# A change to a kernel

A Trainium2 kernel in raw Bass. Each change is traced through the code before it is run; then its result is given, and at the end why.

## The inputs

From the reference program:

~~~python
kernel_name = 'mk_adj_ffn_d1_adj_r2_1a37ab'
_drawn_inputs = setup_inputs
def setup_inputs(seed: int=0):
    np.random.seed(seed)
    _w = jnp.asarray
    def _rec_inputs():
        import jax
        import jax.numpy as jnp
        _gk = jax.random.key(seed)
        x = -0.0002422 + 1 * jax.random.normal(jax.random.fold_in(_gk, 1), (128, 128, 128), jnp.float32)
        _a = jax.random.bernoulli(jax.random.fold_in(_gk, 2), 0.125, (128, 128, 128))
        _a = jnp.logical_or(_a, jnp.swapaxes(_a, -1, -2))
        _a = jnp.logical_or(_a, jnp.eye(128, dtype=bool))
        adj = _a.astype(jnp.int32)
        return (x, adj)
    x, adj = _rec_inputs()
    def _L0_gnn_setup():
        import jax, jax.numpy as jnp
        import numpy as np
        NEG_INF = -9000000000000000.0
        LEAKY_SLOPE = 0.2
        key = jax.random.key(seed)
        k1, k2, k3, k4, k5, k6 = jax.random.split(key, 6)
        B, N, D = (256, 200, 128)
        hidden = jax.random.normal(k1, (B, N, D), dtype=jnp.float32)
        adj = jax.random.randint(k2, (B, N, N), 0, 5, dtype=jnp.int32)
        a0 = jax.random.normal(k3, (D,), dtype=jnp.float32)
        a1 = jax.random.normal(k4, (D,), dtype=jnp.float32)
        a2 = jax.random.normal(k5, (D,), dtype=jnp.float32)
        a3 = jax.random.normal(k6, (D,), dtype=jnp.float32)
        return {'hidden': hidden, 'adj': adj, 'a0': a0, 'a1': a1, 'a2': a2, 'a3': a3}
    _L0_gnn_all = _L0_gnn_setup()
    _L0_gnn_in = {k: v for k, v in _L0_gnn_all.items() if k in ('a0', 'a1', 'a2', 'a3')}
    del _L0_gnn_all
    def _L0_ffn_setup():
        import jax, jax.numpy as jnp
        import numpy as np
        D_MODEL = 128
        N_EXPERTS = 16
        HIDDEN = 256
        SCALE = 0.02
        key = jax.random.key(seed)
        ks = jax.random.split(key, 5)
        x = jax.random.normal(ks[0], (4, 4096, D_MODEL), dtype=jnp.float32)
        gate_w = jax.random.normal(ks[1], (D_MODEL, N_EXPERTS), dtype=jnp.float32) * SCALE
        gate_b = jnp.zeros((N_EXPERTS,), dtype=jnp.float32)
        w1 = jax.random.normal(ks[2], (N_EXPERTS, D_MODEL, HIDDEN), dtype=jnp.float32) * SCALE
        w2 = jax.random.normal(ks[3], (N_EXPERTS, D_MODEL, HIDDEN), dtype=jnp.float32) * SCALE
        w3 = jax.random.normal(ks[4], (N_EXPERTS, HIDDEN, D_MODEL), dtype=jnp.float32) * SCALE
        return {'x': x, 'gate_w': gate_w, 'gate_b': gate_b, 'w1': w1, 'w2': w2, 'w3': w3}
    _L0_ffn_all = _L0_ffn_setup()
    _L0_ffn_in = {k: v for k, v in _L0_ffn_all.items() if k in ('gate_w', 'gate_b', 'w1', 'w2', 'w3')}
    del _L0_ffn_all
    return {'x': x, 'adj': adj, 'L0_gnn_a0': _L0_gnn_in['a0'], 'L0_gnn_a1': _L0_gnn_in['a1'], 'L0_gnn_a2': _L0_gnn_in['a2'], 'L0_gnn_a3': _L0_gnn_in['a3'], 'L0_ffn_gate_w': _L0_ffn_in['gate_w'], 'L0_ffn_gate_b': _L0_ffn_in['gate_b'], 'L0_ffn_w1': _L0_ffn_in['w1'], 'L0_ffn_w2': _L0_ffn_in['w2'], 'L0_ffn_w3': _L0_ffn_in['w3']}
def setup_inputs(seed=0):
    import zlib
    import numpy as np
    out = dict(_drawn_inputs(seed))
    spreads = {'L0_ffn_gate_b': (0.0, 0.8)}
    factors = {'L0_ffn_gate_w': 8.0, 'L0_ffn_w1': 8.0, 'L0_ffn_w2': 8.0, 'L0_ffn_w3': 8.0}
    for name, (base, spread) in spreads.items():
        noise = np.random.default_rng([zlib.crc32(name.encode()), seed]).standard_normal(out[name].shape)
        drawn = base * np.exp(spread * noise) if base else spread * noise
        out[name] = jnp.asarray(drawn.astype(out[name].dtype))
    for name, factor in factors.items():
        out[name] = (out[name] * factor).astype(out[name].dtype)
    return out
~~~

## The kernel

This version passes the check below. Parts that the changes do not touch are left out, as marked.

~~~python
import concourse.bass as bass
from concourse import mybir
from contextlib import ExitStack
def gnn_then_moe(nc: bass.Bass, x, adj, a0, a1, a2, a3, gate_w, gate_b, w1, w2, w3, out):
    f32, bf16, i32, u32, u16 = (mybir.dt.float32, mybir.dt.bfloat16, mybir.dt.int32, mybir.dt.uint32,
                                mybir.dt.uint16)
    ALU, ACT, AX = mybir.AluOpType, mybir.ActivationFunctionType, mybir.AxisListType.X
    ds = bass.ds
    P = 128
    B, N, D = x.shape
    E, _, H = w1.shape
    K = 4
    T = 4
    G = B // T
    C = T * D
    TOP = 2
    EPS = 1e-5
    SLOPE = 0.2
    NEG_INF = -9e15
    TOKENS = B * N
    HC = H // P
    ROW = D + 6
    ROW2 = ROW + D
    RSTD, SHIFT, G0, SLOT1, G1, DEST = range(D, ROW)
    GATE = [G0, G1]
    W2 = 2 * P
    EW = 2 * H + HC * D
    UNIT = 1024
    AREA = 18 * UNIT
    IDLE = AREA - 3 * W2
    ROWS1, ROWS2 = E * AREA, E // 2 * AREA
    TILES = TOKENS // W2 + E
    NOWHERE = 1 << 26
    HB, SB, XQ = 3, 4, 6
    first_list = nc.dram_tensor("first_list", (ROWS1, ROW), f32, kind="Internal").ap()
    second_list = nc.dram_tensor("second_list", (ROWS2, ROW2), f32, kind="Internal").ap()
# ... lines 37 to 40 left out
    with ctx:
        def sb(name, shape, dt=f32):
            return ctx.enter_context(nc.sbuf_tensor(name, shape, dt))
        def pb(name, shape, dt=f32):
            return ctx.enter_context(nc.psum_tensor(name, shape, dt))
        def sem(name):
            return ctx.enter_context(nc.semaphore(name))
        X = sb("X", [P, XQ, C])
        wts = sb("wts", [P, E * EW])
        ident = sb("ident", [P, P])
        S = 8
        late = sb("late", [P, max((2 * K + 6) * C, S * EW)])
        hTa = late[:, 0:K * C].rearrange("p (k c) -> p k c", k=K)
        score = late[:, K * C:(K + 1) * C]
        prob = late[:, (K + 1) * C:(K + 3) * C].rearrange("p (q c) -> p q c", q=2)
        adjt = late[:, (K + 3) * C:(K + 5) * C].bitcast(i32).rearrange("p (q c) -> p q c", q=2)
        adjb = late[:, (K + 5) * C:(K + 6) * C].bitcast(bf16)[:, 0:C]
        pen = late[:, (K + 6) * C:(2 * K + 6) * C].bitcast(bf16).rearrange("p (q k c) -> p q k c", q=2, k=K)
        identb = sb("identb", [P, P], bf16)
        stats1 = sb("stats1", [P, T, 6])
        stats2 = sb("stats2", [P, T, 6])
        mv = sb("mv", [P, 2, 2, T, 2])
        veps = sb("veps", [P, 2, 2, T])
        norm = sb("norm", [P, 2, 2, T, 2])
        minus_half = sb("minus_half", [P, 2, T])
        h = sb("h", [P, HB, C])
        hT = sb("hT", [P, C])
        acol = sb("acol", [P, K])
        probT = sb("probT", [P, C])
        negmax = sb("negmax", [P, 2, T])
        rowsum = sb("rowsum", [P, 2, T])
        rinv = sb("rinv", [P, 2, T])
        stage = sb("stage", [P, SB, T * ROW])
        x2 = sb("x2", [P, 2, C])
        x2T = sb("x2T", [P, C])
        gwt = sb("gwt", [P, E])
        gbias = sb("gbias", [P, E])
        logit = sb("logit", [P, T, E])
        best = sb("best", [P, T, 8])
        bestix = sb("bestix", [P, 2, T, 8], u32)
        eiota = sb("eiota", [P, E])
        onehot = sb("onehot", [P, 2, T, TOP * E], bf16)
        takensum = sb("takensum", [P, TOP * E])
        before = sb("before", [P, TOP * E], bf16)
        hit = sb("hit", [P, T, TOP * E])
        place = sb("place", [P, T])
        nine = sb("nine", [P, E])
        up = sb("up", [P, E])
        upr = sb("upr", [P, E])
        odd = sb("odd", [P, E])
        base = sb("base", [P, TOP * E], bf16)
        unit = sb("unit", [P, P], bf16)
        slot = sb("slot", [P, SB, T], i32)
        gap = sb("gap", [P, 2, T])
        e2 = sb("e2", [P, 2, T])
        den = sb("den", [P, T])
        dest = sb("dest", [P, B], i32)
        lower = sb("lower", [P, P], bf16)
        ones = sb("ones", [P, P], bf16)
        count = sb("count", [P, TOP, E])
        count_i = sb("count_i", [P, TOP, E], i32)
        full_i = sb("full_i", [P, TOP, E], i32)
        seq = sb("seq", [P, TOP, 2 * E])
        skip = sb("skip", [P, TOP, 2 * E])
        zeroE = sb("zeroE", [P, 2 * E])
        entry = sb("entry", [P, 2 * E])
        sign = sb("sign", [P, TOP, 2, E])
# ... lines 108 to 122 left out
        table = sb("table", [P, 2, TOP])
        table_i = sb("table_i", [1, 2, TOP, P], i32)
        padrow = sb("padrow", [P, TOP, E], i32)
        padf = sb("padf", [P, TOP, E])
        pads = sb("pads", [P, TOP, E])
        padding = sb("padding", [P, 2, ROW2])
        TURNS = 4
# ... lines 130 to 134 left out
        bank = [pb(f"bank{i}", [P, 512]) for i in range(4)]
        psS = pb("psS", [P, T, K * D])
        psT, psE, psO, psL = bank
        psG = [psS[:, 0, :], psS[:, 1, :]]
        psU = [psS[:, 2, :], psS[:, 3, :]]
        psX = [bank[0], bank[1]]
        psY = [bank[2], bank[3]]
        s_const = sem("s_const")
        s_const2 = sem("s_const2")
        s_base = sem("s_base")
        s_small = sem("s_small")
        s_x = [sem(f"s_xg{i}") for i in range(XQ)]
        s_adj = [sem(f"s_adj{i}") for i in range(2)]
        s_turn2 = sem("s_turn2")
        s_turn = sem("s_turn")
        s_w = sem("s_w")
        s_st1 = sem("s_st1")
        s_ag1 = sem("s_ag1")
        s_ve = sem("s_ve")
        s_rs = sem("s_rs")
        s_sh = sem("s_sh")
        s_h = sem("s_h")
        s_hTp = sem("s_hTp")
        s_hT = sem("s_hT")
        s_hTa = sem("s_hTa")
        s_S = sem("s_S")
        s_adjb = sem("s_adjb")
        s_pen = sem("s_pen")
        s_sel = sem("s_sel")
        s_nm = sem("s_nm")
        s_leaky = sem("s_leaky")
        s_prob = sem("s_prob")
        s_probTp = sem("s_probTp")
        s_probT = sem("s_probT")
        s_O = sem("s_O")
        s_rinv = sem("s_rinv")
        s_x1 = sem("s_x1")
        s_st2 = sem("s_st2")
        s_ag2 = sem("s_ag2")
        s_x2 = sem("s_x2")
        s_x2Tp = sem("s_x2Tp")
        s_x2T = sem("s_x2T")
        s_L = sem("s_L")
        s_logit = sem("s_logit")
        s_best = sem("s_best")
        s_bestix = sem("s_bestix")
        s_dest = sem("s_dest")
        s_oh = sem("s_oh")
        s_cum = sem("s_cum")
        s_tsum = sem("s_tsum")
        s_before = sem("s_before")
        s_hit = sem("s_hit")
        s_place = sem("s_place")
        s_gap = sem("s_gap")
        s_e2 = sem("s_e2")
        s_den = sem("s_den")
        s_g1 = sem("s_g1")
        s_g2 = sem("s_g2")
        s_slot = sem("s_slot")
        s_scat = [sem(f"s_scat{i}") for i in range(SB)]
        s_pad = sem("s_pad")
        s_count = sem("s_count")
        s_mid = sem("s_mid")
        s_padrow = sem("s_padrow")
        s_tab = sem("s_tab")
        s_tabT = sem("s_tabT")
        s_table = sem("s_table")
        s_padded = [sem(f"s_padded{r}") for r in range(TOP)]
        s_in = [sem(f"s_in{i}") for i in range(S)]
        s_we = [sem(f"s_we{i}") for i in range(S)]
        s_xn = [sem(f"s_xn{i}") for i in range(TURNS)]
        s_xTp = [sem(f"s_xTp{i}") for i in range(TURNS)]
        s_xT = [sem(f"s_xT{i}") for i in range(TURNS)]
        s_G = [sem(f"s_G{i}") for i in range(TURNS)]
        s_U = [sem(f"s_U{i}") for i in range(TURNS)]
        s_silu = [sem(f"s_silu{i}") for i in range(TURNS)]
        s_hid = [sem(f"s_hid{i}") for i in range(TURNS)]
        s_Y = [sem(f"s_Y{i}") for i in range(TURNS)]
        s_y = [sem(f"s_y{i}") for i in range(TURNS)]
        s_z = [sem(f"s_z{i}") for i in range(S)]
        CONSTS = 11
        def stage_v(p):
            return stage[:, p, :].rearrange("p (t c) -> p t c", t=T)
        def wait(eng, s, value):
            if not isinstance(value, int) or value > 0:
                eng.wait_ge(s, value)
        def wait_apart(eng, *waits):
            waits = [(s, v if isinstance(v, int) else eng.snap(v)) for s, v in waits]
            eng.wait_ge(s_const, CONSTS)
            for s, value in waits:
                wait(eng, s, value)
        LAST_LAG = 6
        def steps(body):
            for s in range(G + LAST_LAG):
                body(s, lambda lag: 0 <= s - lag < G)
        def norms(s):
            return slice(0 if s < G else 1, 2 if 0 <= s - 4 < G else 1)
        def tiles(eng, body, ahead, r, parts=()):
            first, end = r * TILES, (r + 1) * TILES
            def fixed(j):
                body(j // S, j % S, lambda d: first <= j + d < end)
            for j in range(first - ahead, first + S):
                fixed(j)
            at = first // S + 1
            for upto_turn, what in (*parts, (end // S - 1, None)):
                with eng.Fori(at, upto_turn) as n:
                    for u in range(S):
                        body(n, u, lambda d: True)
                        if what:
                            what(n, u)
# ... lines 245 to 247 left out
        def done(eng, sems, n, u, d):
            wait(eng, sems[(u + d) % TURNS], n * (S // TURNS) + (u + d) // TURNS + 1)
        block = ctx.enter_context(nc.Block())
        @block.sync
        def _(sp):
            def load_x(g):
                wait(sp, s_x1, g - XQ + 1)
                sp.dma_start(X[:, g % XQ, :].rearrange("p (t d) -> p t d", t=T),
                             x_v[:, ds(g * T, T), :]).then_inc(s_x[g % XQ], 16)
            def load_adj(g):
                wait(sp, s_adjb, g - 1)
                sp.dma_start(adjt[:, g % 2, :].rearrange("p (t d) -> p t d", t=T),
                             adj_v[:, ds(g * T, T), :]).then_inc(s_adj[g % 2], 16)
            def load_expert(e):
                sp.dma_start(wts[:, ds(e * EW, H)], w1[ds(e, 1), :, :].rearrange("e d h -> d (e h)")
                             ).then_inc(s_w, 16)
                sp.dma_start(wts[:, ds(e * EW + H, H)], w2[ds(e, 1), :, :].rearrange("e d h -> d (e h)")
                             ).then_inc(s_w, 16)
                sp.dma_start(wts[:, ds(e * EW + 2 * H, HC * D)].rearrange("p (c o) -> p c o", c=HC),
                             w3[ds(e, 1), :, :].rearrange("e (c p) o -> p (e c) o", p=P)).then_inc(s_w, 16)
# ... lines 268 to 284 left out
            def tile_row(r, j):
                return sp.value_load(table_i[0:1, 1, r, ds(j, 1)], min_val=0, max_val=(ROWS2 if r else ROWS1) - W2)
            def load_rows(r, rows, width, n, u):
                row = tile_row(r, n * S + u - r * TILES)
                sp.dma_start(xin[:, u, :, 0:width], rows[ds(row, W2), :].rearrange("(k p) c -> p k c", p=P)
                             ).then_inc(s_in[u], 16)
            def load_weights(r, n, u):
                e = sp.value_load(table_i[0:1, 0, r, ds(n * S + u - r * TILES, 1)], min_val=0, max_val=E - 1)
                sp.dma_start(we[:, u, :], wts[:, ds(e * EW, EW)]).then_inc(s_we[u], 16)
            def load_tiles(r, rows, width, first, end):
                with sp.Fori(first, end) as n:
                    for u in range(S):
                        sp.wait_ge(s_z[u], n * 32)
                        sp.sem_inc(s_turn, 1)
                        load_rows(r, rows, width, n, u)
                        load_weights(r, n, u)
            for i in range(SB):
                sp.wait_ge(s_scat[i], len(range(i, G, SB)) * T * 16)
            sp.wait_ge(s_w, 3 * E * 16)
            sp.wait_ge(s_padded[0], 16)
# ... lines 305 to 320 left out
            for u in range(S):
                sp.wait_ge(s_z[u], TOP * TILES // S * 32)
        @block.gpsimd
        def _(pool):
            nc.gpsimd.memset(ident[:, :], 0.0).then_inc(s_const2, 1)
            nc.gpsimd.memset(ones[:, :], 1.0).then_inc(s_const2, 1)
            nc.gpsimd.memset(minus_half[:, :, :], -0.5).then_inc(s_const, 1)
            nc.gpsimd.memset(before[:, :], 0.0).then_inc(s_const, 1)
            nc.gpsimd.memset(zeroE[:, :], 0.0).then_inc(s_const, 1)
            nc.gpsimd.memset(padding[:, :, :], 0.0).then_inc(s_const2, 1)
            nc.gpsimd.memset(stage[:, :, :], 0.0).then_inc(s_const, 1)
            nc.gpsimd.iota(eiota[:, :], [[1, E]], base=0, channel_multiplier=0,
                           allow_small_or_imprecise_dtypes=True).then_inc(s_const, 1)
            nc.gpsimd.iota(tileno[:, :], [[0, 1]], base=0, channel_multiplier=1,
                           allow_small_or_imprecise_dtypes=True).then_inc(s_const, 1)
            nc.gpsimd.iota(entry[:, :], [[1, 2 * E]], base=0, channel_multiplier=0,
                           allow_small_or_imprecise_dtypes=True).then_inc(s_const2, 1)
            nc.gpsimd.iota(nine[:, :], [[9, E]], base=0, channel_multiplier=0,
                           allow_small_or_imprecise_dtypes=True).then_inc(s_const2, 1)
            nc.gpsimd.iota(odd[:, :], [[0, E // 2], [1, 2]], base=0, channel_multiplier=0,
                           allow_small_or_imprecise_dtypes=True).then_inc(s_const2, 1)
            nc.gpsimd.iota(dest[:, :], [[N, B]], base=0, channel_multiplier=1).then_inc(s_const, 1)
            nc.gpsimd.memset(unit[:, :], 0.0).then_inc(s_const2, 1)
            pool.wait_ge(s_const2, 7)
            nc.gpsimd.memset(unit[0:1, :], float(UNIT)).then_inc(s_const, 1)
            nc.gpsimd.affine_select(out=ident[:, :], in_=ident[:, :], compare_op=ALU.not_equal, fill=1.0,
                                    base=0, pattern=[[-1, P]], channel_multiplier=1).then_inc(s_const, 1)
            nc.gpsimd.affine_select(out=lower[:, :], in_=ones[:, :], compare_op=ALU.is_gt, fill=0.0,
                                    base=0, pattern=[[1, P]], channel_multiplier=-1).then_inc(s_const, 1)
            nc.gpsimd.memset(padding[:, :, SLOT1:SLOT1 + 1].bitcast(i32), NOWHERE).then_inc(s_pad, 1)
            nc.gpsimd.memset(padding[:, :, DEST:DEST + 1].bitcast(i32), NOWHERE).then_inc(s_pad, 1)
            nc.gpsimd.memset(takensum[:, :], 0.0).then_inc(s_const, 1)
            def step(s, on):
                if on(5):
                    g = s - 5
                    wait(pool, s_scat[g % SB], g // SB * (T * 16))
                    pool.wait_ge(s_sh, s)
                    nc.gpsimd.tensor_copy(stage_v(g % SB)[:, :, DEST].bitcast(i32), dest[:, ds(g * T, T)]
                                          ).then_inc(s_dest, 1)
                    nc.gpsimd.tensor_copy(stage_v(g % SB)[:, :, RSTD:SHIFT + 1], norm[:, (s + 1) % 2, 1, :, :]
                                          ).then_inc(s_dest, 1)
                if s < G + 4:
                    ln, b = norms(s), s % 2
                    pool.wait_ge(s_ve, s + 1)
                    wait(pool, s_sh, s - 1)
                    wait(pool, s_h, min(s - 1, G))
                    wait(pool, s_x2, s - 5)
                    nc.gpsimd.tensor_tensor(norm[:, b, ln, :, 0], veps[:, b, ln, :], minus_half[:, ln, :],
                                            ALU.pow).then_inc(s_rs, 1)
                if on(6):
                    g = s - 6
                    pool.wait_ge(s_dest, 2 * g + 2)
                    pool.wait_ge(s_slot, g + 1)
                    pool.wait_ge(s_g2, g + 1)
                    for t in range(T):
                        pool.indirect_dma_start(
                            first_list[:, :], bass.IndirectOffsetOnAxis(ap=slot[:, g % SB, t:t + 1], axis=0),
                            stage_v(g % SB)[:, t, :], None).then_inc(s_scat[g % SB], 16)
            steps(step)
            def first_out(n, u, on):
                if on(-1):
                    done(pool, s_y, n, u, -1)
                    pool.sem_inc(s_turn2, 1)
                    u = (u - 1) % S
                    for k in range(2):
                        pool.indirect_dma_start(
                            second_list[:, :],
                            bass.IndirectOffsetOnAxis(ap=xin[:, u, k, SLOT1:SLOT1 + 1].bitcast(i32), axis=0),
                            xin[:, u, k, :], None, bounds_check=ROWS2 - 1, oob_is_err=False
                        ).then_inc(s_z[u], 16)
            def second_out(n, u, on):
                if on(-1):
                    done(pool, s_y, n, u, -1)
                    pool.sem_inc(s_turn2, 1)
                    u = (u - 1) % S
                    for k in range(2):
                        pool.indirect_dma_start(
                            out_rows[:, :],
                            bass.IndirectOffsetOnAxis(ap=xin[:, u, k, DEST:DEST + 1].bitcast(i32), axis=0),
                            xin[:, u, k, 0:D], None, bounds_check=TOKENS - 1, oob_is_err=False
                        ).then_inc(s_z[u], 16)
            tiles(pool, first_out, 0, 0)
            tiles(pool, second_out, 0, 1)
            for u in range(S):
                pool.wait_ge(s_z[u], TOP * TILES // S * 32)
        @block.scalar
        def _(act):
            act.wait_ge(s_small, 6 * 16)
            act.wait_ge(s_const, CONSTS)
            def step(s, on):
# ... lines 411 to 415 left out
                if on(6):
                    g = s - 6
                    act.wait_ge(s_gap, g + 1)
                    wait(act, s_g2, g - 1)
                    nc.scalar.activation(e2[:, g % 2, :], gap[:, g % 2, :], ACT.Exp).then_inc(s_e2, 1)
                if on(1):
                    g = s - 1
# ... lines 423 to 444 left out
                if on(0):
                    act.wait_ge(s_sh, s + 1)
                    wait(act, s_O, s - HB + 1)
                    for t in range(T):
                        last = nc.scalar.activation(h[:, s % HB, t * D:(t + 1) * D], X[:, s % XQ, t * D:(t + 1) * D],
                                                    ACT.Identity, scale=norm[:, b, 0, t, 0:1],
                                                    bias=norm[:, b, 0, t, 1:2])
                    last.then_inc(s_h, 1)
                if on(2):
                    g = s - 2
# ... lines 455 to 457 left out
                if on(4):
                    g = s - 4
                    act.wait_ge(s_sh, s + 1)
                    wait(act, s_x2Tp, g - 1)
                    for t in range(T):
                        last = nc.scalar.activation(
                            x2[:, g % 2, t * D:(t + 1) * D], stage_v(g % SB)[:, t, 0:D], ACT.Identity,
                            scale=norm[:, b, 1, t, 0:1], bias=norm[:, b, 1, t, 1:2])
                    last.then_inc(s_x2, 1)
            steps(step)
            def tile(n, u, on):
                w = u % 2
                if on(0):
                    done(act, s_hid, n, u, -2)
                    done(act, s_G, n, u, 0)
                    nc.scalar.activation(silu[:, w, :], psG[w], ACT.Silu).then_inc(s_silu[u % TURNS], 1)
                if on(1):
                    done(act, s_U, n, u, -1)
                    done(act, s_xTp, n, u, 1)
                    nc.scalar.activation(xT[:, 1 - w, :], psX[1 - w][:, 0:W2], ACT.Copy
                                         ).then_inc(s_xT[(u + 1) % TURNS], 1)
            def pad_first(n, u):
                row = act.value_load(padrow[0:1, 0, ds(n * S + u - S, 1)], min_val=0, max_val=ROWS1 - W2)
                act.dma_start(first_list[ds(row, W2), :].rearrange("(p k) c -> p k c", k=2), padding[:, :, 0:ROW]
                              ).then_inc(s_padded[0], 16)
            def pad_second(n, u):
                row = act.value_load(padrow[0:1, 1, ds(n * S + u - S - E, 1)], min_val=0, max_val=ROWS2 - W2)
                act.dma_start(second_list[ds(row, W2), :].rearrange("(p k) c -> p k c", k=2), padding[:, :, :]
                              ).then_inc(s_padded[1], 16)
# ... lines 487 to 491 left out
        def _(dve):
            v = nc.vector
            dve.wait_ge(s_small, 6 * 16)
            dve.wait_ge(s_const, CONSTS)
            v.tensor_scalar(base[:, 0:E], eiota[:, :], float(AREA // UNIT), None, ALU.mult).then_inc(s_base, 1)
            v.tensor_scalar(sign[:, 0, 0, :], zeroE[:, 0:E], 1.0, None, ALU.add).then_inc(s_base, 1)
            v.tensor_scalar(sign[:, 1, 0, :], odd[:, :], -2.0, 1.0, ALU.mult, ALU.add).then_inc(s_base, 1)
            v.scalar_tensor_tensor(up[:, :], odd[:, :], float(AREA // UNIT // 2 - 1), nine[:, :], ALU.mult, ALU.add
                                   ).then_inc(s_base, 1)
            dve.wait_ge(s_base, 4)
            v.tensor_tensor(base[:, E:2 * E], up[:, :], sign[:, 1, 0, :], ALU.mult).then_inc(s_base, 1)
            v.tensor_scalar(start[:, 0, 0, :], eiota[:, :], float(AREA), None, ALU.mult).then_inc(s_base, 1)
            v.tensor_scalar(upr[:, :], up[:, :], float(UNIT), None, ALU.mult).then_inc(s_base, 1)
            dve.wait_ge(s_base, 7)
            v.scalar_tensor_tensor(start[:, 1, 0, :], odd[:, :], -float(W2 - 1), upr[:, :], ALU.mult, ALU.add
                                   ).then_inc(s_base, 1)
            dve.wait_ge(s_base, 8)
# ... lines 509 to 512 left out
            v.tensor_copy(identb[:, :], ident[:, :])
            v.tensor_scalar(seq[:, 0, E:2 * E], zeroE[:, 0:E], 1.0, None, ALU.add)
            v.tensor_scalar(seq[:, 1, E:2 * E], zeroE[:, 0:E], 1.0, None, ALU.add).then_inc(s_base, 1)
            def step(s, on):
                if on(2):
# ... lines 518 to 520 left out
                    v.tensor_reduce(score.rearrange("p (t d) -> p t d", t=T),
                                    psS[:, :, :].rearrange("p t (k d) -> p t d k", k=K), AX, ALU.max
                                    ).then_inc(s_sel, 1)
                if on(0):
                    dve.wait_ge(s_x[s % XQ], (s // XQ + 1) * 16)
                    wait(dve, s_ag1, s)
                    for t in range(T):
                        last = v.bn_stats(stats1[:, t, :], X[:, s % XQ, t * D:(t + 1) * D])
                    last.then_inc(s_st1, 1)
                if on(2):
                    g, p = s - 2, s % 2
                    dve.wait_ge(s_sel, g + 1)
                    wait(dve, s_probTp, g - 1)
                    v.scalar_tensor_tensor(prob[:, p, :], score, SLOPE, score, ALU.mult, ALU.max
                                           ).then_inc(s_leaky, 1)
                if on(0):
                    dve.wait_ge(s_st1, s + 1)
                    wait(dve, s_sh, s - 1)
                    for t in range(T):
                        last = v.bn_aggr(mv[:, s % 2, 0, t, :], stats1[:, t, :])
                    last.then_inc(s_ag1, 1)
                if s < G + 4:
                    ln, b = norms(s), s % 2
                    wait(dve, s_ag1, min(s + 1, G))
                    wait(dve, s_ag2, s - 3)
                    wait(dve, s_rs, s - 1)
                    v.tensor_scalar(veps[:, b, ln, :], mv[:, b, ln, :, 1], EPS, None, ALU.add).then_inc(s_ve, 1)
                if on(2):
                    g, p = s - 2, s % 2
                    dve.wait_ge(s_leaky, g + 1)
                    v.tensor_reduce(negmax[:, p, :], prob[:, p, :].rearrange("p (t d) -> p t d", t=T),
                                    AX, ALU.max, negate=True).then_inc(s_nm, 1)
                if on(6):
                    g, q = s - 6, (s - 6) % 2
                    grp = stage_v(g % SB)
                    dve.wait_ge(s_e2, g + 1)
                    v.tensor_scalar(den[:, :], e2[:, q, :], 1.0, None, ALU.add).then_inc(s_den, 1)
                    dve.wait_ge(s_cum, g + 1)
                    dve.wait_ge(s_L, min(g + 2, G))
                    v.tensor_tensor(hit[:, :, :], psL[:, T * E:T * E + T * TOP * E].rearrange("p (t e) -> p t e", t=T),
                                    onehot[:, q, :, :], ALU.mult).then_inc(s_hit, 1)
                    dve.wait_ge(s_tsum, g + 1)
                    v.tensor_tensor(before[:, :], before[:, :], takensum[:, :], ALU.add).then_inc(s_before, 1)
                    dve.wait_ge(s_den, g + 1)
                    v.reciprocal(grp[:, :, G0], den[:, :]).then_inc(s_g1, 1)
                    dve.wait_ge(s_hit, g + 1)
                    v.tensor_reduce(place[:, :], hit[:, :, E:2 * E], AX, ALU.add).then_inc(s_place, 1)
                    wait(dve, s_scat[g % SB], g // SB * (T * 16))
                    with nc.allow_low_precision(reason="whole numbers under 2 ** 24"):
                        v.tensor_reduce(slot[:, g % SB, :], hit[:, :, 0:E], AX, ALU.add)
                    dve.wait_ge(s_g1, g + 1)
                    v.tensor_tensor(grp[:, :, G1], e2[:, q, :], grp[:, :, G0], ALU.mult).then_inc(s_g2, 1)
                    dve.wait_ge(s_place, g + 1)
                    v.scalar_tensor_tensor(grp[:, :, SLOT1].bitcast(i32), place[:, :], -1.0, place[:, :],
                                           ALU.mult, ALU.max).then_inc(s_slot, 1)
                if on(3):
                    g, q = s - 3, (s - 3) % 2
                    dve.wait_ge(s_prob, g + 1)
                    v.reciprocal(rinv[:, q, :], rowsum[:, q, :]).then_inc(s_rinv, 1)
                if on(3):
                    g, q = s - 3, (s - 3) % 2
                    dve.wait_ge(s_O, g + 1)
                    dve.wait_ge(s_rinv, g + 1)
                    wait(dve, s_scat[g % SB], g // SB * (T * 16))
                    for t in range(T):
                        last = v.scalar_tensor_tensor(stage_v(g % SB)[:, t, 0:D], psO[:, t * D:(t + 1) * D],
                                                      rinv[:, q, t:t + 1], X[:, g % XQ, t * D:(t + 1) * D],
                                                      ALU.mult, ALU.add)
                    last.then_inc(s_x1, 1)
                if on(0):
                    dve.wait_ge(s_adjb, s + 1)
                    wait(dve, s_S, s - 1)
                    for k in range(K):
                        last = v.tensor_scalar(pen[:, s % 2, k, :], adjb, float(k + 1), NEG_INF / SLOPE,
                                               ALU.not_equal, ALU.mult)
                    last.then_inc(s_pen, 1)
                if on(3):
                    g = s - 3
                    dve.wait_ge(s_x1, g + 1)
                    wait(dve, s_ag2, g)
                    for t in range(T):
                        last = v.bn_stats(stats2[:, t, :], stage_v(g % SB)[:, t, 0:D])
                    last.then_inc(s_st2, 1)
                if s < G + 4:
                    ln, b = norms(s), s % 2
                    dve.wait_ge(s_rs, s + 1)
                    wait(dve, s_h, min(s - 1, G))
                    wait(dve, s_x2, s - 5)
                    wait(dve, s_dest, 2 * (s - 6) + 2)
                    v.scalar_tensor_tensor(norm[:, b, ln, :, 1], mv[:, b, ln, :, 0], -1.0, norm[:, b, ln, :, 0],
                                           ALU.mult, ALU.mult).then_inc(s_sh, 1)
                if on(3):
                    g = s - 3
                    dve.wait_ge(s_st2, g + 1)
                    wait(dve, s_sh, s)
                    for t in range(T):
                        last = v.bn_aggr(mv[:, (s + 1) % 2, 1, t, :], stats2[:, t, :])
                    last.then_inc(s_ag2, 1)
                if on(5):
                    g, q = s - 5, (s - 5) % 2
                    dve.wait_ge(s_L, g + 1)
                    v.tensor_tensor(logit[:, :, :], psL[:, 0:T * E].rearrange("p (t e) -> p t e", t=T),
                                    gbias[:, :].unsqueeze(1).to_broadcast([P, T, E]), ALU.add
                                    ).then_inc(s_logit, 1)
                    dve.wait_ge(s_logit, g + 1)
                    for t in range(T):
                        last = v.max(best[:, t, :], logit[:, t, :])
                    last.then_inc(s_best, 1)
                    dve.wait_ge(s_best, g + 1)
                    for t in range(T):
                        last = v.max_index(bestix[:, q, t, :], best[:, t, :], logit[:, t, :])
                    last.then_inc(s_bestix, 1)
# ... lines 633 to 640 left out
                    wait(dve, s_before, g)
                    v.tensor_reduce(takensum[:, :], onehot[:, q, :, :].rearrange("p t e -> p e t"), AX, ALU.add
                                    ).then_inc(s_tsum, 1)
            steps(step)
            links = [0]
            def link(ins):
                links[0] += 1
                ins.then_inc(s_mid, 1)
                dve.wait_ge(s_mid, links[0])
            both = [P, TOP, 2 * E]
            first = (slice(None), slice(None), 0, slice(None))
            dve.wait_ge(s_base, 9)
            dve.wait_ge(s_count, 1)
            total = psL[:, 0:TOP * E].rearrange("p (r e) -> p r e", r=TOP)
            v.tensor_copy(count[:, :, :], total)
            link(v.tensor_copy(count_i[:, :, :], total))
            v.tensor_tensor(pads[:, :, :], count[:, :, :], sign[first], ALU.mult)
            link(v.tensor_scalar(full_i[:, :, :], count_i[:, :, :], W2.bit_length() - 1, None,
                                 ALU.arith_shift_right))
            v.tensor_copy(seq[:, :, 0:E], full_i[:, :, :])
            v.tensor_copy(skip[:, :, E:2 * E], full_i[:, :, :])
            link(v.tensor_tensor(padf[:, :, :], pads[:, :, :], start[first], ALU.add))
            for r in range(TOP):
                last = v.tensor_tensor_scan(upto[:, r, :], seq[:, r, :], zeroE[:, :], 0.0, ALU.add, ALU.add)
            link(last)
            v.tensor_scalar(past[:, :, :], upto[:, :, :], tileno[:, 0:1], None, ALU.is_le)
            link(v.tensor_tensor(behind[:, :, :], upto[:, :, :], seq[:, :, :], ALU.subtract))
            v.tensor_copy(padrow[:, :, :], padf[:, :, :]).then_inc(s_padrow, 1)
            v.tensor_reduce(which[:, :], past[:, :, :], AX, ALU.add)
            link(v.tensor_scalar(within[:, :, :], behind[:, :, :], -1.0, tileno[:, 0:1], ALU.mult, ALU.add))
            link(v.tensor_tensor(within2[:, :, :], within[:, :, :], skip[:, :, :], ALU.add))
            v.tensor_scalar(idle[:, :], which[:, :], 2.0 * E - 0.5, None, ALU.is_gt)
            v.tensor_tensor(mine[:, :, :], entry[:, :].unsqueeze(1).to_broadcast(both),
                            which[:, :].unsqueeze(2).to_broadcast(both), ALU.is_equal)
            link(v.scalar_tensor_tensor(within3[:, :, :], within2[:, :, :], float(W2),
                                        sign[:, :, :, :].rearrange("p r a e -> p r (a e)"), ALU.mult, ALU.mult))
            v.tensor_tensor(myexp[:, :, :, :], mine[:, :, :].rearrange("p r (a e) -> p r a e", a=2),
                            eiota[:, :].unsqueeze(1).unsqueeze(1).to_broadcast([P, TOP, 2, E]), ALU.mult)
            link(v.tensor_tensor(within4[:, :, :], within3[:, :, :],
                                 start[:, :, :, :].rearrange("p r a e -> p r (a e)"), ALU.add))
            link(v.tensor_tensor(myrow[:, :, :], within4[:, :, :], mine[:, :, :], ALU.mult))
            v.tensor_reduce(table[:, 0, :], myexp[:, :, :, :].rearrange("p r a e -> p r (a e)"), AX, ALU.add)
            link(v.tensor_reduce(trow[:, :], myrow[:, :, :], AX, ALU.add))
            v.scalar_tensor_tensor(table[:, 1, :], idle[:, :], float(IDLE), trow[:, :], ALU.mult, ALU.add
                                   ).then_inc(s_tab, 1)
            dve.wait_ge(s_tabT, 1)
            v.tensor_copy(table_i[:, :, :, :], psT[0:1, :].rearrange("p (a r j) -> p a r j", a=2, r=TOP)
                          ).then_inc(s_table, 1)
            def tile(r, n, u, on):
                w = u % 2
                if on(0):
                    done(dve, s_Y, n, u, -2)
                    done(dve, s_U, n, u, 0)
                    done(dve, s_silu, n, u, 0)
                    v.tensor_tensor(hid[:, w, :], silu[:, w, :], psU[w], ALU.mult).then_inc(s_hid[u % TURNS], 1)
                if on(-1):
                    k = (u - 1) % S
                    done(dve, s_Y, n, u, -1)
                    for t in range(2):
                        at = xin[:, k, t, 0:D]
                        last = v.scalar_tensor_tensor(at, psY[1 - w][:, t * D:(t + 1) * D],
                                                      xin[:, k, t, GATE[r]:GATE[r] + 1], at, ALU.mult, ALU.add)
                    last.then_inc(s_y[k % TURNS], 1)
                if on(2) and r == 0:
                    k = (u + 2) % S
                    wait(dve, s_in[k], (n + (u + 2) // S + 1) * 16)
                    for t in range(2):
                        last = v.tensor_scalar(xin[:, k, t, ROW:ROW2], xin[:, k, t, 0:D], xin[:, k, t, RSTD:RSTD + 1],
                                               xin[:, k, t, SHIFT:SHIFT + 1], ALU.mult, ALU.add)
                    last.then_inc(s_xn[k % TURNS], 1)
            for r in range(TOP):
                tiles(dve, lambda n, u, on: tile(r, n, u, on), 2, r)
        @block.tensor
        def _(pe):
# ... lines 715 to 718 left out
            def step(s, on):
                if on(1):
# ... lines 721 to 723 left out
                    for t in range(T):
                        mm(psS[:, t, :], hT[:, t * D:(t + 1) * D], hTa[:, :, t * D:(t + 1) * D],
                           start=True, stop=False)
                    pe.wait_ge(s_pen, g + 1)
                    for t in range(T):
                        last = mm(psS[:, t, :], identb[:, :], pen[:, g % 2, :, t * D:(t + 1) * D],
                                  start=False, stop=True)
                    last.then_inc(s_S, 1)
                if on(2):
# ... lines 733 to 739 left out
                if on(0):
                    pe.wait_ge(s_h, s + 1)
                    wait(pe, s_hT, s)
                    for t in range(T):
# ... lines 744 to 746 left out
                if on(2):
# ... lines 748 to 750 left out
                    for t in range(T):
                        c = slice(t * D, (t + 1) * D)
                        last = mm(psO[:, c], probT[:, c], h[:, g % HB, c], start=True, stop=True)
                    last.then_inc(s_O, 1)
                if on(5):
# ... lines 756 to 759 left out
                    LE = TOP * E
                    at = psL[:, T * E:T * E + T * LE].rearrange("p (t e) -> p t e", e=LE)
                    oh = onehot[:, g % 2, :, :]
                    mm(at, unit[:, :], base[:, :].unsqueeze(1).to_broadcast([P, T, LE]), start=True, stop=False)
                    mm(at, lower[:, :], oh, start=False, stop=False)
                    for t in range(T - 1):
                        n = T - 1 - t
                        mm(at[:, t + 1:, :], ones[:, :], oh[:, t:t + 1, :].to_broadcast([P, n, LE]),
                           start=False, stop=False)
                    mm(at, ones[:, :], before[:, :].unsqueeze(1).to_broadcast([P, T, LE]), start=False, stop=True
                       ).then_inc(s_cum, 1)
                if on(4):
                    g = s - 4
                    pe.wait_ge(s_x2, g + 1)
                    wait(pe, s_probT, min(s - 1, G))
                    for t in range(T):
                        last = nc.tensor.transpose(psE[:, t * D:(t + 1) * D], x2[:, g % 2, t * D:(t + 1) * D],
# ... lines 777 to 779 left out
                    for t in range(T):
                        last = mm(psL[:, t * E:(t + 1) * E], x2T[:, t * D:(t + 1) * D], gwt[:, :],
                                  start=True, stop=True)
                    last.then_inc(s_L, 1)
            steps(step)
            pe.wait_ge(s_before, G)
            pe.wait_ge(s_hit, G)
            mm(psL[:, 0:TOP * E], ones[:, :], before[:, :], start=True, stop=True).then_inc(s_count, 1)
            pe.wait_ge(s_tab, 1)
            for a in range(2):
                for r in range(TOP):
                    c = (a * TOP + r) * P
                    last = mm(psT[0:1, c:c + P], table[:, a, r:r + 1], ident[:, :], start=True, stop=True)
            last.then_inc(s_tabT, 1)
            pe.wait_ge(s_w, 3 * E * 16)
            pe.wait_ge(s_table, 1)
            def tile(r, n, u, on):
                w = u % 2
                if on(0):
# ... lines 799 to 801 left out
                    for half, out, s_out in ((0, psG[w], s_G), (1, psU[w], s_U)):
                        for c in range(HC):
                            last = mm(out[:, c * W2:(c + 1) * W2],
                                      we[:, u, half * H + c * P:half * H + (c + 1) * P], xT[:, w, :],
                                      start=True, stop=True)
                        last.then_inc(s_out[u % TURNS], 1)
                if on(1):
# ... lines 809 to 830 left out
_INS = ['x', 'adj', 'L0_gnn_a0', 'L0_gnn_a1', 'L0_gnn_a2', 'L0_gnn_a3', 'L0_ffn_gate_w', 'L0_ffn_gate_b',
        'L0_ffn_w1', 'L0_ffn_w2', 'L0_ffn_w3']
_OUTS = [((128, 128, 128), 'float32')]
def kernel(**inputs):
# ... lines 835 to 840 left out
    for name in _INS:
        a = _np.ascontiguousarray(inputs[name])
        arrays[f"in_{name}_dram"] = a
        args.append(nc.dram_tensor(f"in_{name}_dram", a.shape, _mybir.dt.from_np(a.dtype), kind="ExternalInput").ap())
    for i, (shape, dtype) in enumerate(_OUTS):
        dt = _mybir.dt.from_np(_np.dtype(dtype))
        args.append(nc.dram_tensor(f"out_{i}_dram", shape, dt, kind="ExternalOutput").ap())
    gnn_then_moe(nc, *args)
    r = _run(nc, [arrays], core_ids=[0])
    got = tuple(r.results[0][f"out_{i}_dram"] for i in range(len(_OUTS)))
    return got[0]
~~~

## The check

Each version is built for the chip and then run in the instruction-level simulator with its race detector on. The run must end, and the outputs must be finite and agree with the reference within bounds. A version can fail by a data race, a semaphore race, a deadlock, NaN or inf, wrong values, a read of memory that it has not written, or a refusal by the build. The simulator fills memory that was never written with NaN and refuses most reads of bytes that still belong to an earlier tile.

## Change 1, to the kernel above

~~~diff
--- before.py
+++ after.py
@@ -63,6 +63,8 @@
         veps = sb("veps", [P, 2, 2, T])
         norm = sb("norm", [P, 2, 2, T, 2])
         minus_half = sb("minus_half", [P, 2, T])
+        negmean = sb("negmean", [P, 2, T])
+        negplace = sb("negplace", [P, T])
         h = sb("h", [P, HB, C])
         hT = sb("hT", [P, C])
         acol = sb("acol", [P, K])
@@ -153,6 +155,8 @@
         s_ve = sem("s_ve")
         s_rs = sem("s_rs")
         s_sh = sem("s_sh")
+        s_neg = sem("s_neg")
+        s_negp = sem("s_negp")
         s_h = sem("s_h")
         s_hTp = sem("s_hTp")
         s_hT = sem("s_hT")
@@ -191,6 +195,7 @@
         s_g1 = sem("s_g1")
         s_g2 = sem("s_g2")
         s_slot = sem("s_slot")
+        s_slot0 = sem("s_slot0")
         s_scat = [sem(f"s_scat{i}") for i in range(SB)]
         s_pad = sem("s_pad")
         s_count = sem("s_count")
@@ -361,16 +366,38 @@
                                           ).then_inc(s_dest, 1)
                 if s < G + 4:
                     ln, b = norms(s), s % 2
+                    wait(pool, s_ag1, min(s + 1, G))
+                    wait(pool, s_ag2, s - 3)
+                    nc.gpsimd.tensor_scalar(veps[:, b, ln, :], mv[:, b, ln, :, 1], EPS, None, ALU.add
+                                            ).then_inc(s_ve, 1)
+                    nc.gpsimd.tensor_scalar(negmean[:, ln, :], mv[:, b, ln, :, 0], -1.0, None, ALU.mult
+                                            ).then_inc(s_neg, 1)
                     pool.wait_ge(s_ve, s + 1)
-                    wait(pool, s_sh, s - 1)
                     wait(pool, s_h, min(s - 1, G))
                     wait(pool, s_x2, s - 5)
+                    wait(pool, s_dest, 2 * (s - 6) + 2)
                     nc.gpsimd.tensor_tensor(norm[:, b, ln, :, 0], veps[:, b, ln, :], minus_half[:, ln, :],
                                             ALU.pow).then_inc(s_rs, 1)
+                    pool.wait_ge(s_rs, s + 1)
+                    pool.wait_ge(s_neg, s + 1)
+                    nc.gpsimd.tensor_tensor(norm[:, b, ln, :, 1], negmean[:, ln, :], norm[:, b, ln, :, 0], ALU.mult
+                                            ).then_inc(s_sh, 1)
+                if on(6):
+                    g = s - 6
+                    grp = stage_v(g % SB)
+                    pool.wait_ge(s_place, g + 1)
+                    nc.gpsimd.tensor_scalar(negplace[:, :], place[:, :], -1.0, None, ALU.mult).then_inc(s_negp, 1)
+                    pool.wait_ge(s_g1, g + 1)
+                    nc.gpsimd.tensor_tensor(grp[:, :, G1], e2[:, g % 2, :], grp[:, :, G0], ALU.mult
+                                            ).then_inc(s_g2, 1)
+                    pool.wait_ge(s_negp, g + 1)
+                    nc.gpsimd.tensor_tensor(grp[:, :, SLOT1].bitcast(i32), place[:, :], negplace[:, :], ALU.max
+                                            ).then_inc(s_slot, 1)
                 if on(6):
                     g = s - 6
                     pool.wait_ge(s_dest, 2 * g + 2)
                     pool.wait_ge(s_slot, g + 1)
+                    pool.wait_ge(s_slot0, g + 1)
                     pool.wait_ge(s_g2, g + 1)
                     for t in range(T):
                         pool.indirect_dma_start(
@@ -539,12 +566,6 @@
                     for t in range(T):
                         last = v.bn_aggr(mv[:, s % 2, 0, t, :], stats1[:, t, :])
                     last.then_inc(s_ag1, 1)
-                if s < G + 4:
-                    ln, b = norms(s), s % 2
-                    wait(dve, s_ag1, min(s + 1, G))
-                    wait(dve, s_ag2, s - 3)
-                    wait(dve, s_rs, s - 1)
-                    v.tensor_scalar(veps[:, b, ln, :], mv[:, b, ln, :, 1], EPS, None, ALU.add).then_inc(s_ve, 1)
                 if on(2):
                     g, p = s - 2, s % 2
                     dve.wait_ge(s_leaky, g + 1)
@@ -562,17 +583,13 @@
                     dve.wait_ge(s_tsum, g + 1)
                     v.tensor_tensor(before[:, :], before[:, :], takensum[:, :], ALU.add).then_inc(s_before, 1)
                     dve.wait_ge(s_den, g + 1)
+                    wait(dve, s_scat[g % SB], g // SB * (T * 16))
                     v.reciprocal(grp[:, :, G0], den[:, :]).then_inc(s_g1, 1)
                     dve.wait_ge(s_hit, g + 1)
+                    wait(dve, s_slot, g)
                     v.tensor_reduce(place[:, :], hit[:, :, E:2 * E], AX, ALU.add).then_inc(s_place, 1)
-                    wait(dve, s_scat[g % SB], g // SB * (T * 16))
                     with nc.allow_low_precision(reason="whole numbers under 2 ** 24"):
-                        v.tensor_reduce(slot[:, g % SB, :], hit[:, :, 0:E], AX, ALU.add)
-                    dve.wait_ge(s_g1, g + 1)
-                    v.tensor_tensor(grp[:, :, G1], e2[:, q, :], grp[:, :, G0], ALU.mult).then_inc(s_g2, 1)
-                    dve.wait_ge(s_place, g + 1)
-                    v.scalar_tensor_tensor(grp[:, :, SLOT1].bitcast(i32), place[:, :], -1.0, place[:, :],
-                                           ALU.mult, ALU.max).then_inc(s_slot, 1)
+                        v.tensor_reduce(slot[:, g % SB, :], hit[:, :, 0:E], AX, ALU.add).then_inc(s_slot0, 1)
                 if on(3):
                     g, q = s - 3, (s - 3) % 2
                     dve.wait_ge(s_prob, g + 1)
@@ -601,14 +618,6 @@
                     for t in range(T):
                         last = v.bn_stats(stats2[:, t, :], stage_v(g % SB)[:, t, 0:D])
                     last.then_inc(s_st2, 1)
-                if s < G + 4:
-                    ln, b = norms(s), s % 2
-                    dve.wait_ge(s_rs, s + 1)
-                    wait(dve, s_h, min(s - 1, G))
-                    wait(dve, s_x2, s - 5)
-                    wait(dve, s_dest, 2 * (s - 6) + 2)
-                    v.scalar_tensor_tensor(norm[:, b, ln, :, 1], mv[:, b, ln, :, 0], -1.0, norm[:, b, ln, :, 0],
-                                           ALU.mult, ALU.mult).then_inc(s_sh, 1)
                 if on(3):
                     g = s - 3
                     dve.wait_ge(s_st2, g + 1)
~~~

### Trace

1. Diff, in order.
 - New SBUF buffers: `negmean` [P,2,T], `negplace` [P,T].
 - New semaphores: `s_neg`, `s_negp`, `s_slot0`.
 - Pool norm block: now writes `veps` and `negmean` and both columns of `norm`. It loses the `s_sh, s - 1` wait and gains waits on `s_ag1`, `s_ag2`, `s_dest`, `s_rs`, `s_neg`.
 - Pool on(6): writes `negplace`, G1, SLOT1, and waits on `s_place`, `s_g1`, `s_negp`. The scatter also waits on `s_slot0`.
 - DVE: the `veps` and shift blocks go, and so do the G1 and SLOT1 writes. The `s_scat` wait moves ahead of G0. `wait(dve, s_slot, g)` precedes `place`. The slot reduce increments `s_slot0`.

2. Resources and legality. The two buffers hold 32 and 16 bytes a partition, so growth is small. The printed semaphore list adds up to 131, now 134, under the 256 on the core, of which some are reserved. Every new Pool operand (`mv`, `veps`, `negmean`, `norm`, `place`, `negplace`, `e2`, `stage`) is in SBUF, so the ban on GpSimd touching PSUM is not met. `negmean` is written before its read under the same name and the same `ln`, and `negplace` is written whole.

3. Is `mv` ready for Pool? In step s, Pool waits on `s_ag1 >= min(s+1, G)` and `s_ag2 >= s-3`.
 - At s=0 that is the first `bn_aggr` into mv[:,0,0].
 - At s=4 it is ag1 5 and ag2 1. DVE step 3 wrote mv[:, (3+1)%2, 1], parity 0, which is parity 4%2.
 - At s=G+3=35 `ln` is 1:2, with ag1 32 and ag2 32; DVE step 34 wrote parity 1. These agree.

4. May DVE overwrite `mv` too early? on(0) waits on `s_sh >= s-1`, so step s-2's multiply is complete. It had waited for `s_rs` and `s_neg`, and `s_rs` comes after the `veps` read. on(3) waits on `s_sh >= s` and writes parity (s+1)%2, last read in step s-1. Both counts cover both Pool readers.

5. `norm` reuse. Pool writes parity b at step s.
 - ACT's h reads of step s-2 are covered by `s_h >= s-1`, and its x2 reads of g=s-6 by `s_x2 >= s-5`.
 - The copy to `stage` at step s-1 is covered by `s_dest >= 2s-10`, exactly its second increment. At s=6 that is 2.
 - The multiply of step s-2 read column 0. Step s-1 waits on `s_rs >= s` and `s_neg >= s`, raised by later Pool instructions, so it is finished. The removed `s_sh` wait is replaced here.
 - `veps` of parity b was last read by the pow of step s-2, which that step's own `s_rs` wait closes.

6. `negmean` has no parity dimension. The write in step s is `nc.gpsimd.tensor_scalar(negmean[:, ln, :], ...)`; the last reader is the multiply of step s-1, which raises `s_sh` to s. Does Pool see `s_sh >= s` before that write?
 - s=5 and later: on(5) has `pool.wait_ge(s_sh, s)`. Closed, up to s=35.
 - s=1: on(5) is off. Pool's earlier waits are `s_rs >= 1` and `s_neg >= 1`, both met before the step-0 multiply issues, then `s_ag1 >= 2`. `s_ve >= 2` is waited on only after the write.
 - s=2, 3, 4: the same, plus `s_ag2 >= 1` at s=4.

7. Could `s_ag1 >= s+1` carry that order indirectly? DVE's `bn_aggr` of step s waits on `s_sh >= s-1`, one short. At s=4, DVE step 3 on(3) waited on `s_sh >= 3`, where 4 is needed. DVE's pen block of step s-1 waits on `s_adjb >= s`. The ACT line raising it is left out, so whether it follows h of step s-1 is unseen. Through the printed waits nothing reaches `s_sh >= s`. The removed DVE line `dve.wait_ge(s_rs, s + 1)` would not have covered the multiply either.

8. How bad is it? Both are Pool instructions on the same partitions. The Trainium skill's GPSIMD page says core k serves its own 16 partitions and starts the next instruction after finishing its share, and that consecutive Pool instructions are no barrier between cores. Its stale-read warning concerns partitions of a different core. Here each core reads and then writes only its own, so silicon likely gives right values. For the detector it is a write after a read with no semaphore between them. The surrounding code guards that kind on one engine: `wait(dve, s_ag1, s)` before `stats1`, `wait(dve, s_ag2, g)` before `stats2`, and `wait(dve, s_before, g)` before `takensum`. This suggests, without proving, that the check demands the order.

9. `negplace`: its reader raises `s_slot` to g+1, and Pool waits on that before the scatter in the same step. Closed. `place`: DVE overwrites it after `s_slot >= g`, which is Pool's max of g-1. Closed.

10. `e2` and G1. Pool reads `e2` after `s_g1 >= g+1`, which follows DVE's wait on `s_e2`. ACT overwrites that parity after `s_g2 >= g-1`, meaning group g-2 is done, its `den` read included. G1 and SLOT1 reuse `stage` slot g%4. DVE waited on `s_scat` before raising `s_g1`, and Pool waits on `s_g1` before both writes. For g=4 that is s_scat[0] >= 64, all four scatters of g=0. Closed.

11. `slot` and `hit`. The reduce into `slot` follows the moved `s_scat` wait, and the scatter waits on `s_slot0`. `hit` is rewritten one step later, after DVE waits on increments of later DVE work such as `s_st2`. Closed.

12. Deadlock? Pool's norm of step s needs `s_ag1` from DVE's on(0), which stands before DVE's on(6). DVE's on(6) needs `s_slot >= g` from Pool step s-1, which needs `s_place` of DVE step s-1. At s=7: `s_slot >= 1`, from Pool step 6. Each edge points backward; no cycle in the printed lines.

13. Values: (-mean)·rstd is the old product, and max(p, -p) is the old form. No change.

14. Weighing: every exchange between engines closes. The one open place is single-buffered `negmean` in steps 1 to 4, where Pool overwrites it without a wait on the multiply's `s_sh`. The forecast is a data race reported there. A detector that takes same-engine issue order as enough for a write after a read would let the version pass.

Verdict before the run: it fails with a data race (chance of passing: 45 in 100).

### Result

The version was refused by the build.

~~~text
AssertionError: tensor_tensor on nc.gpsimd: an integer max needs in0, in1 and out of one dtype, got dt.float32, dt.float32 and dt.int32 (neuron-cc: NCC_EBIR028 "Integer TensorTensor operation max requires matching dtypes for all operands"); convert first, or use nc.vector.tensor_tensor
  line 328, in gnn_then_moe: @block.gpsimd
  line 406, in _: steps(step)
  line 234, in steps: body(s, lambda lag: 0 <= s - lag < G)
  line 394, in step: nc.gpsimd.tensor_tensor(grp[:, :, SLOT1].bitcast(i32), place[:, :], negplace[:, :], ALU.max
~~~

## Why change 1 failed

Another version passed the same check. Against the failing version (the hunks that bear on the fault; 4 others are left out):

~~~diff
--- before.py
+++ after.py
@@ -370,6 +365,7 @@
                     wait(pool, s_ag2, s - 3)
                     nc.gpsimd.tensor_scalar(veps[:, b, ln, :], mv[:, b, ln, :, 1], EPS, None, ALU.add
                                             ).then_inc(s_ve, 1)
+                    wait(pool, s_sh, s)
                     nc.gpsimd.tensor_scalar(negmean[:, ln, :], mv[:, b, ln, :, 0], -1.0, None, ALU.mult
                                             ).then_inc(s_neg, 1)
                     pool.wait_ge(s_ve, s + 1)
@@ -385,19 +381,13 @@
                 if on(6):
                     g = s - 6
                     grp = stage_v(g % SB)
-                    pool.wait_ge(s_place, g + 1)
-                    nc.gpsimd.tensor_scalar(negplace[:, :], place[:, :], -1.0, None, ALU.mult).then_inc(s_negp, 1)
                     pool.wait_ge(s_g1, g + 1)
                     nc.gpsimd.tensor_tensor(grp[:, :, G1], e2[:, g % 2, :], grp[:, :, G0], ALU.mult
                                             ).then_inc(s_g2, 1)
-                    pool.wait_ge(s_negp, g + 1)
-                    nc.gpsimd.tensor_tensor(grp[:, :, SLOT1].bitcast(i32), place[:, :], negplace[:, :], ALU.max
-                                            ).then_inc(s_slot, 1)
                 if on(6):
                     g = s - 6
                     pool.wait_ge(s_dest, 2 * g + 2)
                     pool.wait_ge(s_slot, g + 1)
-                    pool.wait_ge(s_slot0, g + 1)
                     pool.wait_ge(s_g2, g + 1)
                     for t in range(T):
                         pool.indirect_dma_start(
@@ -586,10 +576,10 @@
                     wait(dve, s_scat[g % SB], g // SB * (T * 16))
                     v.reciprocal(grp[:, :, G0], den[:, :]).then_inc(s_g1, 1)
                     dve.wait_ge(s_hit, g + 1)
-                    wait(dve, s_slot, g)
-                    v.tensor_reduce(place[:, :], hit[:, :, E:2 * E], AX, ALU.add).then_inc(s_place, 1)
                     with nc.allow_low_precision(reason="whole numbers under 2 ** 24"):
-                        v.tensor_reduce(slot[:, g % SB, :], hit[:, :, 0:E], AX, ALU.add).then_inc(s_slot0, 1)
+                        v.tensor_reduce(grp[:, :, SLOT1].bitcast(i32), hit[:, :, E:2 * E], AX, ALU.add,
+                                        apply_absolute_value=True)
+                        v.tensor_reduce(slot[:, g % SB, :], hit[:, :, 0:E], AX, ALU.add).then_inc(s_slot, 1)
                 if on(3):
                     g, q = s - 3, (s - 3) % 2
                     dve.wait_ge(s_prob, g + 1)
~~~

The build stops at the new Pool instruction `nc.gpsimd.tensor_tensor(grp[:, :, SLOT1].bitcast(i32), place[:, :], negplace[:, :], ALU.max)`. `place` and `negplace` are made by `sb` with its default `f32`, while the output is the `stage` column bitcast to `i32`. The message prints exactly that triple: dt.float32, dt.float32 and dt.int32. The deciding rule comes from the message: on `nc.gpsimd`, a `tensor_tensor` max with an integer operand needs in0, in1 and out of one dtype. The GPSIMD page asks for one 32-bit integer dtype only for the exact integer add and does not state the rule for max.

Before the change, DVE did this work with `v.scalar_tensor_tensor(grp[:, :, SLOT1].bitcast(i32), place[:, :], -1.0, place[:, :], ALU.mult, ALU.max)`. That is another instruction on another engine, and it built with the same f32 inputs and i32 output.

The repair is a cure. It deletes the Pool max and the `negplace` product, and lets DVE write SLOT1 with `v.tensor_reduce(..., apply_absolute_value=True)`. The following `slot` reduce raises `s_slot`, which Pool awaits before the scatter. G1 stays on Pool, where all operands are f32.

On a chip. The build refuses this version, so no program exists and nothing reaches a chip.

The trace in hindsight. Step 2 went wrong. It closed legality with "Every new Pool operand ... is in SBUF", so it tested memory only and never set down a dtype. It weighed no instruction by type, the SLOT1 write included. Step 13 looked at the same instruction, "max(p, -p) is the old form", and compared values only. The code showed `.bitcast(i32)` on the output beside two buffers declared without a dtype, and an operation moved from `scalar_tensor_tensor` on DVE to `tensor_tensor` on Pool. The GPSIMD page's one-dtype condition for the integer add was a hint to ask the same of max.

Steps 6 to 8 named an unguarded overwrite of `negmean` in steps 1 to 4. The printed waits support that, but the build stopped earlier, so the simulator never tested it. Step 14 was wrong to call it "the one open place" and to forecast a data race: the dtypes of the SLOT1 write were open too, and they decided the result. The passing version does not have that gap: it adds `wait(pool, s_sh, s)` before the write. The semaphore totals of 131 and 134 recount correctly.

To carry over. When an operation moves from a Vector instruction to a GpSimd `tensor_tensor`, write down the dtype of in0, in1 and out, bitcasts included. An integer max there is refused when the three differ.
